# A change to a kernel

A Trainium2 kernel in raw Bass. Each change is traced through the code before it is run; then its result is given, and at the end why.

## The inputs

From the reference program:

~~~python
kernel_name = 'mk_recurrent_d1_jaxref_r8_e7a584'
_drawn_inputs = setup_inputs
def setup_inputs(seed: int=0):
    np.random.seed(seed)
    _w = jnp.asarray
    def _L0_attn_setup():
        import jax, jax.numpy as jnp
        import numpy as np
        DIM = 512
        N_HEADS = 32
        HEAD_DIM = DIM // N_HEADS
        key = jax.random.key(seed)
        k0, k1, k2, k3, k4 = jax.random.split(key, 5)
        B, T = (2, 256)
        x = jax.random.normal(k0, (B, T, DIM), dtype=jnp.float32)
        s = 1.0 / np.sqrt(DIM)
        wq = jax.random.normal(k1, (DIM, DIM), dtype=jnp.float32) * s
        wk = jax.random.normal(k2, (DIM, HEAD_DIM), dtype=jnp.float32) * s
        wv = jax.random.normal(k3, (DIM, HEAD_DIM), dtype=jnp.float32) * s
        wo = jax.random.normal(k4, (DIM, DIM), dtype=jnp.float32) * s
        return {'x': x, 'wq': wq, 'wk': wk, 'wv': wv, 'wo': wo}
    _L0_attn_in = _L0_attn_setup()
    def _L0_ffn_setup():
        import jax, jax.numpy as jnp
        import numpy as np
        THRESHOLD = 3.0
        def _ste_quant_rows(a):
            scale = jnp.max(jnp.abs(a), axis=-1, keepdims=True) / 127.0
            scale = jnp.maximum(scale, 1e-08)
            q = jnp.clip(jnp.round(a / scale), -127.0, 127.0) * scale
            return a + jax.lax.stop_gradient(q - a)
        def _linear8bit(x, W, b):
            col_max = jnp.max(jnp.abs(x), axis=tuple(range(x.ndim - 1)))
            outlier = col_max > THRESHOLD
            x_in = jnp.where(outlier, 0.0, x)
            x_out = jnp.where(outlier, x, 0.0)
            y = _ste_quant_rows(x_in) @ _ste_quant_rows(W).T
            y = y + x_out @ W.T + b
            return y
        key = jax.random.key(seed)
        k1, k2, k3, k4, k5 = jax.random.split(key, 5)
        dim1, dim2 = (512, 2048)
        x = jax.random.normal(k1, (4, 256, dim1), dtype=jnp.float32)
        W1 = jax.random.normal(k2, (dim2, dim1), dtype=jnp.float32) * 0.02
        b1 = jax.random.normal(k3, (dim2,), dtype=jnp.float32) * 0.01
        W2 = jax.random.normal(k4, (dim1, dim2), dtype=jnp.float32) * 0.02
        b2 = jax.random.normal(k5, (dim1,), dtype=jnp.float32) * 0.01
        return {'x': x, 'W1': W1, 'b1': b1, 'W2': W2, 'b2': b2}
    _L0_ffn_in = _L0_ffn_setup()
    _d = {'L0_attn_x': _L0_attn_in['x'], 'L0_attn_wq': _L0_attn_in['wq'], 'L0_attn_wk': _L0_attn_in['wk'], 'L0_attn_wv': _L0_attn_in['wv'], 'L0_attn_wo': _L0_attn_in['wo'], 'L0_ffn_W1': _L0_ffn_in['W1'], 'L0_ffn_b1': _L0_ffn_in['b1'], 'L0_ffn_W2': _L0_ffn_in['W2'], 'L0_ffn_b2': _L0_ffn_in['b2']}
    _x0 = _d['L0_attn_x']
    _d['L0_attn_x'] = jax.random.normal(jax.random.fold_in(jax.random.key(seed), 1), (4, 512, 512), dtype=_x0.dtype)
    del _x0
    return _d
def setup_inputs(seed=0):
    import zlib
    import numpy as np
    out = dict(_drawn_inputs(seed))
    spreads = {}
    factors = {'L0_ffn_b1': 64.0, 'L0_ffn_b2': 62.185}
    for name, (base, spread) in spreads.items():
        noise = np.random.default_rng([zlib.crc32(name.encode()), seed]).standard_normal(out[name].shape)
        drawn = base * np.exp(spread * noise) if base else spread * noise
        out[name] = jnp.asarray(drawn.astype(out[name].dtype))
    for name, factor in factors.items():
        out[name] = (out[name] * factor).astype(out[name].dtype)
    return out
~~~

## The kernel

This version passes the check below. Parts that the changes do not touch are left out, as marked.

~~~python
from contextlib import ExitStack
import concourse.bass as bass
from concourse import mybir
ALU = mybir.AluOpType
ACT = mybir.ActivationFunctionType
AX_X = mybir.AxisListType.X
F32 = mybir.dt.float32
F32R = mybir.dt.float32r
BF16 = mybir.dt.bfloat16
P = 128
BANK = 512
LN_EPS = 1e-5
# ... lines 13 to 16 left out
NEG = -1e30
def block_layernorm_attention_ffn(nc, x, wq, wk, wv, wo, W1, b1, W2, b2, out):
    B, T, D = x.shape
    HD = wk.shape[1]
    H = D // HD
    F = W1.shape[0]
    N = B * T
    KT = D // P
    NT = N // P
    QT = T // P
    FT = F // P
    HPF = P // HD
    U = B * KT
    NPAIR = HPF // 2
# ... lines 31 to 36 left out
    SPILL = 7
    h_d = nc.dram_tensor("h_scratch", (SPILL, P, N), F32, kind="Internal").ap()
    w2t_d = nc.dram_tensor("w2t_scratch", (FT, P, D), F32, kind="Internal").ap()
    with ExitStack() as whole:
        def sem(name):
            return whole.enter_context(nc.semaphore(name))
        def sb_in(ctx):
            return lambda name, shape, dt=F32: ctx.enter_context(nc.sbuf_tensor(name, shape, dt))
        sb = sb_in(whole)
        ps = whole.enter_context(nc.psum_tensor("ps", [P, 8, BANK], F32))
# ... lines 47 to 51 left out
        magic_row = sb("magic_row", [P, D])
        inlier_row = sb("inlier_row", [P, D])
# ... lines 54 to 57 left out
        sa = sb_in(attn_ctx)
        woh = sa("woh", [P, KT, D], F32R)
        wol = sa("wol", [P, KT, D], F32R)
# ... lines 61 to 90 left out
        s_x = [sem(f"x_loaded{g}") for g in range(B)]
# ... lines 92 to 121 left out
        with nc.Block() as block:
            @block.sync
            def _(sp):
# ... lines 125 to 144 left out
                sp.wait_ge(s_xns, 16 * B)
            @block.gpsimd
            def _(pool):
                steps = [0]
                def step(ins):
                    steps[0] += 1
                    ins.then_inc(s_pool, 1)
# ... lines 152 to 156 left out
                step(nc.gpsimd.affine_select(out=ident[:, :], in_=ident[:, :], compare_op=ALU.is_equal, fill=0.0,
                                             base=0, pattern=[[-1, P]], channel_multiplier=1))
                nc.gpsimd.tensor_copy(ident_b[:, :], ident[:, :]).then_inc(s_const, 1)
                step(nc.gpsimd.memset(hidden_mask[:, :, :], 0.0))
                nc.gpsimd.affine_select(out=hidden_mask[:, :, :], in_=hidden_mask[:, :, :], compare_op=ALU.is_ge,
                                        fill=NEG, base=0, pattern=[[0, 2], [-1, P]],
                                        channel_multiplier=1).then_inc(s_const, 1)
# ... lines 164 to 170 left out
                for n, lo, size, v in bands:
                    step(nc.gpsimd.memset(band[:, :], v))
                    step(nc.gpsimd.affine_select(out=band[:, :], in_=band[:, :], compare_op=ALU.is_ge,
                                                 fill=0.0, base=-lo, pattern=[[0, 1]], channel_multiplier=1))
                    step(nc.gpsimd.affine_select(out=band[:, :], in_=band[:, :], compare_op=ALU.is_ge,
                                                 fill=0.0, base=lo + size - 1, pattern=[[0, 1]],
                                                 channel_multiplier=-1))
# ... lines 178 to 181 left out
            def _(act):
# ... lines 183 to 186 left out
                def high(use, dst):
                    n = a_at[use]
                    act.wait_ge(s_pa, n + 1)
                    nc.scalar.copy(dst, ps[:, n % 8, :]).then_inc(s_pah, 1)
                deviation(0)
                act.wait_ge(s_wload["wkv"], 16 * 7)
                nc.scalar.copy(wkvh[:, :, :], wkv_in[:, :, :]).then_inc(s_wh, 1)
                act.wait_ge(s_wload["wq"], 16)
                nc.scalar.copy(wqh[:, :, :], w_in[:, :, :]).then_inc(s_wh, 1)
                for g in range(B):
# ... lines 197 to 207 left out
                    nc.scalar.copy(kvh[:, :].bitcast(F32R), ps[:, n % 8, :]).then_inc(s_pah, 1)
# ... lines 209 to 211 left out
                nc.scalar.copy(woh[:, :, :], w_in[:, :, :]).then_inc(s_wh, 1)
            @block.vector
            def _(dve):
                steps = [0]
                def step(ins):
                    steps[0] += 1
                    ins.then_inc(s_dve, 1)
                    dve.wait_ge(s_dve, steps[0])
                def layernorm(g):
                    r = slice(QT * g, QT * (g + 1))
                    dve.wait_ge(s_x[g], 16)
                    for i in range(QT * g, QT * (g + 1)):
                        last = nc.vector.bn_stats(bnst[:, i, :], xa[:, i, :])
                    step(last)
                    for i in range(QT * g, QT * (g + 1)):
                        last = nc.vector.bn_aggr(mv[:, i, :], bnst[:, i, :])
# ... lines 228 to 232 left out
                    step(nc.vector.tensor_tensor(nt_[:, r], nt_[:, r], ve[:, r], ALU.mult))
                    step(nc.vector.tensor_scalar(nt_[:, r], nt_[:, r], -0.5, 1.5, ALU.mult, ALU.add))
                    step(nc.vector.tensor_tensor(rstd[:, r], rstd[:, r], nt_[:, r], ALU.mult))
                    for i in range(QT * g, QT * (g + 1)):
                        last = nc.vector.tensor_scalar(xa[:, i, :], xa[:, i, :], mv[:, i, 0:1], rstd[:, i:i + 1],
                                                       ALU.subtract, ALU.mult)
                    last.then_inc(s_xn, 1)
                def weight_low(dst, src, hi, n):
                    dve.wait_ge(s_wh, n)
                    nc.vector.tensor_tensor(dst, src, hi.bitcast(F32), ALU.subtract).then_inc(s_wl, 1)
                def low(use, dst, hi):
                    n = a_at[use]
                    dve.wait_ge(s_pah, high_at[use] + 1)
                    nc.vector.tensor_tensor(dst, ps[:, n % 8, :], hi.bitcast(F32), ALU.subtract).then_inc(s_paf, 1)
                high_at = {use: n for n, use in enumerate(u for u in a_order if u[0] in ("t", "kv", "q"))}
# ... lines 248 to 250 left out
                for g in range(B):
                    if g + 1 < B:
                        layernorm(g + 1)
                    for k in range(KT):
                        n = a_at[("t", g, k)]
                        dve.wait_ge(s_pah, high_at[("t", g, k)] + 1)
                        nc.vector.tensor_reduce(colmax[:, k, g:g + 1], ps[:, n % 8, :], AX_X, ALU.max,
# ... lines 258 to 266 left out
                    step(nc.vector.tensor_tensor(kvl[:, :], kvf[:, :], kvh[:, :], ALU.subtract))
                    for p in range(2):
                        step(nc.vector.tensor_scalar(km[:, g, p, :], kvh[:, :], cols[:, p:p + 1], None, ALU.mult))
                        step(nc.vector.scalar_tensor_tensor(out=km[:, g, p, :], in0=kvl[:, :],
                                                            scalar=cols[:, 2 + p:3 + p],
                                                            in1=km[:, g, p, :].bitcast(F32),
                                                            op0=ALU.mult, op1=ALU.add))
                        ins = nc.vector.tensor_scalar(ks[:, g, p, :], km[:, g, p, :].bitcast(F32),
                                                      cols[:, 4 + p:5 + p], None, ALU.add)
                    ins.then_inc(s_paf, 1)
                    for k in range(KT):
                        low(("q", g, k), big_l[:, k, T * g:T * (g + 1)], big_h[:, k, T * g:T * (g + 1)])
                    n = a_at[("v", g, 0)]
                    dve.wait_ge(s_pa, n + 1)
                    nc.vector.tensor_copy(vones[:, g, :, 0:HD],
                                          ps[:, n % 8, :].rearrange("p (j c) -> p j c", c=P)[:, :, P - HD:P]
# ... lines 283 to 285 left out
                nc.vector.tensor_copy(b1_col[:, :], ps[:, n % 8, 0:FT]).then_inc(s_paf, 1)
                step(nc.vector.tensor_reduce(colm[:, :], colmax[:, :, :], AX_X, ALU.max))
                step(nc.vector.tensor_scalar(magc[:, :], colm[:, :], THRESHOLD, MAGIC, ALU.is_le, ALU.mult))
                for k in range(KT):
                    last = nc.vector.tensor_scalar(diag[:, k, :], ident_b[:, :], magc[:, k:k + 1], None, ALU.mult)
                last.then_inc(s_magc, 1)
                n = a_at[("magic", 0, 0)]
                dve.wait_ge(s_pa, n + 1)
                step(nc.vector.tensor_copy(magic_row[:, :], ps[:, n % 8, :]))
                step(nc.vector.tensor_scalar(inlier_row[:, :], magic_row[:, :], 0.0, None, ALU.is_gt))
                weight_low(wol[:, :, :], w_in[:, :, :], woh[:, :, :], 3)
            @block.tensor
            def _(pe):
                pe.wait_ge(s_const, N_CONST)
                def bank(use):
                    n = a_at[use]
                    if n >= 8:
                        pe.wait_ge(s_paf, n - 7)
                    return ps[:, n % 8, :]
                def three(dst, lh, ll, rh, rl):
                    for k in range(KT):
                        nc.tensor.matmul(dst, lh(k), rh(k), start=(k == 0), stop=False)
                        nc.tensor.matmul(dst, lh(k), rl(k), start=False, stop=False)
                        last = nc.tensor.matmul(dst, ll(k), rh(k), start=False, stop=(k == KT - 1))
                    return last
                for g in range(B):
                    pe.wait_ge(s_xn, g + 1)
                    for k in range(KT):
                        dst = bank(("t", g, k))
                        for j in range(QT):
                            last = nc.tensor.transpose(dst[:, P * j:P * (j + 1)],
                                                       xa[:, QT * g + j, P * k:P * (k + 1)], ident[:, :])
                        last.then_inc(s_pa, 1)
# ... lines 319 to 324 left out
                    for f in range(KT):
                        dst = bank(("q", g, f))
                        c = slice(P * f, P * (f + 1))
                        last = three(dst, lambda k: wqh[:, k, c], lambda k: wql[:, k, c],
# ... lines 329 to 331 left out
                    for j in range(QT):
                        last = nc.tensor.transpose(dst[:, P * j:P * (j + 1)], kvf[:, P * j:P * (j + 1)], ident[:, :])
                        if j == QT - 2:
                            last.then_inc(s_qkv, 1)
                    last.then_inc(s_pa, 1)
# ... lines 337 to 339 left out
                dst = bank(("magic", 0, 0))
                pe.wait_ge(s_magc, 1)
                for k in range(KT):
                    last = nc.tensor.matmul(dst[:, P * k:P * (k + 1)], ones_b[:, :], diag[:, k, :],
                                            start=True, stop=True)
                last.then_inc(s_pa, 1)
        prep.close()
        stack = [sa(f"stack{i}", [P, NPAIR, T], F32R) for i in range(3)]
        NP_ = NPAIR * sum(T - P * k for k in range(QT))
        probs = sa("probs", [P, NP_])
        P_OFF = [NPAIR * sum(T - P * j for j in range(k)) for k in range(QT)]
        rowmax = sa("rowmax", [P, 2, QT, HPF])
        mh = sa("mh", [HPF, T], F32R)
        ml = sa("ml", [HPF, T], F32R)
        ta = sa("ta", [P, T // 32, 32])
# ... lines 355 to 368 stand in the diff
                 (2, 0, 2), (2, 2, 2), (3, 0, 4)]
        NB = len(BANKS)
        KT_END = [4, 8, 10, 11]
        s_z = sem("stacks_zeroed")
        s_sq = [sem(f"stack_queries{i}") for i in range(3)]
        s_sm = [sem(f"stack_maxima{i}") for i in range(3)]
        s_max = sem("max_scores_full")
        s_red = sem("max_reduced")
        s_st = sem("scores_full")
        s_exp = sem("exp_done")
        s_msk = sem("probs_masked")
        s_pv = sem("pv_done")
        s_pvf = sem("pv_bank_taken")
        s_ah = sem("attended_high")
        s_al = sem("attended_low")
        s_mf = sem("misc_full")
        s_xst = sem("x_scale_step")
        s_mh = sem("maxima_high")
        s_ml = sem("maxima_low")
        s_ob = sem("projected_evicted")
        s_obs = [sem(f"projected_stored{i}") for i in range(2)]
        s_xl = sem("xn_tile_loaded")
        s_xm = sem("x_inliers_ready")
        s_xt = sem("x_scaled_ready")
        s_xr = sem("x_rounded_ready")
        s_xe = sem("x_quantized_ready")
        s_xes = sem("x_quantized_stored")
# ... lines 396 to 420 stand in the diff
            def evict(act, b, j):
                n = misc_at[("o", b, j)]
                i = QT * b + j
# ... lines 424 to 430 stand in the diff
                    dve.wait_ge(s_xe, i)
                nc.vector.tensor_reduce(xs[:, 0:1], xm[:, :], AX_X, ALU.max,
                                        apply_absolute_value=True).then_inc(s_xst, 1)
                dve.wait_ge(s_xst, 3 * i + 1)
                nc.vector.tensor_scalar(xs[:, 1:2], xs[:, 0:1], 1.0 / QMAX, SCALE_MIN, ALU.mult,
                                        ALU.max).then_inc(s_xst, 1)
                dve.wait_ge(s_xst, 3 * i + 2)
                nc.vector.reciprocal(xs[:, 0:1], xs[:, 1:2]).then_inc(s_xst, 1)
                dve.wait_ge(s_xst, 3 * i + 3)
                nc.vector.scalar_tensor_tensor(out=xm[:, :], in0=xi[:, :], scalar=xs[:, 0:1], in1=magic_row[:, :],
                                               op0=ALU.mult, op1=ALU.add).then_inc(s_xt, 1)
            @block.sync
            def _(sp):
                def queries(u):
                    b, f = divmod(u, KT)
                    if u >= 3:
                        sp.wait_ge(s_st, 2 * NB * (u - 2))
                    tok = slice(T * b, T * (b + 1))
                    for hp in range(NPAIR):
                        src = slice(2 * HD * hp, 2 * HD * (hp + 1))
                        for n, part in enumerate((big_h, big_l, big_h)):
                            sp.dma_start(stack[u % 3][2 * HD * n:2 * HD * (n + 1), hp, :].bitcast(F32),
                                         part[src, f, tok].bitcast(F32)).then_inc(s_sq[u % 3], 16)
                def maxima(u):
                    sp.wait_ge(s_mh, u + 1)
                    sp.wait_ge(s_ml, u + 1)
                    for n, part in enumerate((mh, ml)):
                        r = 6 * HD + 2 * n
                        sp.dma_start(stack[u % 3][r:r + 2, :, :].bitcast(F32),
                                     part[:, :].bitcast(F32)).then_inc(s_sm[u % 3], 16)
                sp.wait_ge(s_z, 3)
                queries(0)
# ... lines 463 to 482 stand in the diff
                for i in range(2):
                    sp.wait_ge(s_obs[i], 16 * NT // 2)
                sp.wait_ge(s_xes, 16 * NT)
            @block.gpsimd
# ... lines 487 to 512 stand in the diff
                    u, s_ = scored(g)
                    if 0 <= u < U and s_ < 2 * NB:
                        n = 2 * NB * u + s_
                        p, i = divmod(s_, NB)
                        kt, h0, nh = BANKS[i]
                        w = T - P * kt
                        act.wait_ge(s_st, n + 1)
# ... lines 520 to 532 stand in the diff
                        nc.scalar.mul(xq[:, :], xm[:, :], xs[:, 1:2]).then_inc(s_xe, 1)
                    if maximized(g, 2) >= 0:
                        u = maximized(g, 2)
                        n = misc_at[("m", u, 0)]
# ... lines 537 to 545 stand in the diff
                def step(ins, wait=True):
                    steps[0] += 1
                    ins.then_inc(s_d2, 1)
                    if wait:
                        dve.wait_ge(s_d2, steps[0])
                def normalize(u, part):
                    if part == 0:
                        dve.wait_ge(s_pv, pv_count(u, 0, QT - 1))
# ... lines 554 to 564 stand in the diff
                        step(nc.vector.reciprocal(rec[:, 1, :], tb[:, :, HD]))
                        for p, t in ((0, ta), (1, tb)):
                            r = rec[:, p, :].rearrange("p (a o) -> p a o", o=1).broadcast_to([P, T // 32, HD])
                            step(nc.vector.tensor_tensor(tn[:, :, HD * p:HD * (p + 1)], t[:, :, 0:HD], r,
                                                         ALU.mult), False)
                    if part == 3:
                        dve.wait_ge(s_d2, 5 * u + 4)
                        step(nc.vector.transpose(ta[:, :, :].rearrange("p a b -> p (a b)"),
# ... lines 573 to 580 stand in the diff
                        hp, m = divmod(c, 6)
                        qt, p0, npar = PIECES[m]
                        w = P * (qt + 1)
# ... lines 584 to 602 stand in the diff
                def max_piece(u, c):
                    hp, m = divmod(c, 6)
                    qt, p0, npar = PIECES[m]
                    n = CH * u + c
# ... lines 607 to 615 stand in the diff
                                     start=False, stop=True).then_inc(s_max, 1)
                def scores(u, s):
                    p, i = divmod(s, NB)
                    kt, h0, nh = BANKS[i]
                    w = T - P * kt
# ... lines 621 to 661 stand in the diff
                    for qt in range(QT):
                        last = nc.tensor.transpose(dst[0:HPF, P * qt:P * (qt + 1)], rowmax[:, u % 2, qt, :],
                                                   ident[:, :])
                    last.then_inc(s_mf, 1)
                for g in range(STEPS):
                    if g < CH * U:
                        max_piece(*divmod(g, CH))
                    if maximized(g, 1) >= 0:
                        maxima(maximized(g, 1))
                    u, s_ = scored(g)
# ... lines 672 to 680 stand in the diff
        ffn = ExitStack()
        sf = sb_in(ffn)
        ON = FT - SPILL
        h_on = sf("h_on", [P, ON, N])
        absmax = sf("absmax", [P, N])
        w1_scale = sf("w1_scale", [P, FT])
        w2_scale = sf("w2_scale", [P, KT])
        magic2 = sf("magic2", [P, FT])
        one = ExitStack()
        s1 = sb_in(one)
        xe = [s1(f"xe{i}", [P, D]) for i in range(2)]
        w1n = [s1(f"w1n{i}", [P, D]) for i in range(2)]
        w1t = [s1(f"w1t{i}", [P, D]) for i in range(2)]
        w1h = [s1(f"w1h{i}", [P, KT, P], F32R) for i in range(2)]
        w1l = [s1(f"w1l{i}", [P, KT, P], F32R) for i in range(2)]
# ... lines 696 to 725 left out
        for f in range(FT):
            for c in range(NC):
                if f == 0 and c + 1 < NC:
                    aux += [("x", QT * (c + 1) + i) for i in range(QT)]
                if c == 1:
                    aux.append(("w2", f))
                if c == 2 and f + 1 < FT:
                    aux.append(("w1", f + 1))
        aux_at = {use: n for n, use in enumerate(aux)}
        with nc.Block() as block:
# ... lines 736 to 743 left out
            def _(sp):
# ... lines 745 to 753 left out
                for i in range(NT):
# ... lines 755 to 758 left out
                for f in range(FT):
                    if f + 2 < FT:
                        load_w1(f + 2)
                    j, part = divmod(f, KT)
                    sp.wait_ge(s_w2ev, f + 1)
                    sp.dma_start(w2t_d[KT * part:KT * (part + 1), :, P * j:P * (j + 1)].rearrange("q p o -> p q o"),
                                 w2e[f % 2][:, :].rearrange("p (q o) -> p q o", q=KT)).then_inc(s_w2st_d[f % 2], 16)
                    if part == KT - 1 and j + 1 < KT:
# ... lines 767 to 774 left out
            def _(pool):
                nc.gpsimd.memset(absmax[:, :], 0.0).then_inc(s_acc, 1)
                def round_w1(f):
                    pool.wait_ge(s_w1m, f + 1)
                    nc.gpsimd.tensor_tensor(w1t[f % 2][:, :], w1t[f % 2][:, :], magic_row[:, :],
                                            ALU.subtract).then_inc(s_w1r, 1)
# ... lines 781 to 785 left out
            def _(act):
                def high_w1(f):
# ... lines 788 to 791 left out
                    nc.scalar.copy(w1h[f % 2][:, :, :].rearrange("p k f -> p (k f)"),
                                   ps[:, 4 + n % 4, :]).then_inc(s_w1hi, 1)
                def high_x(i):
                    n = aux_at[("x", i)]
                    act.wait_ge(s_aux, n + 1)
                    nc.scalar.copy(big_h[:, :, P * i:P * (i + 1)],
                                   ps[:, 4 + n % 4, :].rearrange("p (k t) -> p k t", k=KT)).then_inc(s_xh, 1)
# ... lines 799 to 801 left out
                for f in range(FT):
                    for c in range(NC):
# ... lines 804 to 812 left out
                        if c == 1:
# ... lines 814 to 817 left out
                            nc.scalar.copy(w2e[f % 2][:, :], ps[:, 4 + n % 4, :]).then_inc(s_w2ev, 1)
# ... lines 819 to 824 left out
            def _(dve):
                def scale_w1(f):
# ... lines 827 to 837 left out
                    nc.vector.scalar_tensor_tensor(out=w1t[f % 2][:, :], in0=w1n[f % 2][:, :], scalar=cst[:, 1:2],
                                                   in1=magic_row[:, :], op0=ALU.mult, op1=ALU.add).then_inc(s_w1m, 1)
                def low_w1(f):
                    n = aux_at[("w1", f)]
                    dve.wait_ge(s_w1hi, f + 1)
                    nc.vector.tensor_tensor(w1l[f % 2][:, :, :].rearrange("p k f -> p (k f)"), ps[:, 4 + n % 4, :],
                                            w1h[f % 2][:, :, :].rearrange("p k f -> p (k f)").bitcast(F32),
                                            ALU.subtract).then_inc(s_w1lo, 1)
                def low_x(i):
                    n = aux_at[("x", i)]
                    dve.wait_ge(s_xh, i + 1)
                    nc.vector.tensor_tensor(big_l[:, :, P * i:P * (i + 1)],
                                            ps[:, 4 + n % 4, :].rearrange("p (k t) -> p k t", k=KT),
                                            big_h[:, :, P * i:P * (i + 1)].bitcast(F32),
                                            ALU.subtract).then_inc(s_xlo, 1)
                def scale_w2(j):
# ... lines 854 to 862 left out
                    nc.vector.tensor_scalar(w2n[:, :], w2n[:, :], cst[:, 3:4], None, ALU.mult).then_inc(s_w2s, 1)
                def feature_max(f):
# ... lines 865 to 868 left out
                    nc.vector.tensor_scalar(magic2[:, f:f + 1], inl2[:, f:f + 1], THRESHOLD, MAGIC, ALU.is_le,
                                            ALU.mult).then_inc(s_c2, 1)
# ... lines 871 to 899 left out
            def _(pe):
                def aux_bank(use):
                    n = aux_at[use]
                    if n >= 4:
                        kind, i = aux[n - 4]
                        pe.wait_ge({"x": s_xlo, "w1": s_w1lo, "w2": s_w2ev}[kind], i + 1)
                    return ps[:, 4 + n % 4, :]
                def transpose_x(i):
                    dst = aux_bank(("x", i))
                    pe.wait_ge(s_xel[i % 2], 16 * (i // 2 + 1))
                    for k in range(KT):
                        last = nc.tensor.transpose(dst[:, P * k:P * (k + 1)], xe[i % 2][:, P * k:P * (k + 1)],
                                                   ident[:, :])
                    last.then_inc(s_aux, 1)
                def transpose_w1(f):
                    dst = aux_bank(("w1", f))
                    pe.wait_ge(s_w1r, f + 1)
                    for k in range(KT):
                        last = nc.tensor.transpose(dst[:, P * k:P * (k + 1)], w1t[f % 2][:, P * k:P * (k + 1)],
                                                   ident[:, :])
                    last.then_inc(s_aux, 1)
                def transpose_w2(f):
                    j, part = divmod(f, KT)
                    dst = aux_bank(("w2", f))
                    pe.wait_ge(s_w2s, j + 1)
                    for q in range(KT):
                        c = P * (KT * part + q)
                        last = nc.tensor.transpose(dst[:, P * q:P * (q + 1)], w2n[:, c:c + P], ident[:, :])
                    last.then_inc(s_aux, 1)
# ... lines 929 to 931 left out
                for f in range(FT):
                    pe.wait_ge(s_w1lo, f + 1)
                    for c in range(NC):
# ... lines 935 to 947 left out
                        for k in range(KT):
                            nc.tensor.matmul(dst, w1h[f % 2][:, k, :], big_h[:, k, t], start=(k == 0), stop=False)
                            nc.tensor.matmul(dst, w1h[f % 2][:, k, :], big_l[:, k, t], start=False, stop=False)
                            last = nc.tensor.matmul(dst, w1l[f % 2][:, k, :], big_h[:, k, t], start=False,
                                                    stop=(k == KT - 1))
                        last.then_inc(s_hb, 1)
# ... lines 954 to 1003 left out
        with nc.Block() as block:
            @block.sync
            def _(sp):
# ... lines 1007 to 1045 left out
                for i in range(2):
                    sp.wait_ge(s_out[i], 16 * NT // 2)
# ... lines 1048 to 1064 left out
            def _(act):
                for g in range(QT + 1):
                    act.wait_ge(s_bc, g + 1)
                    if g == 0:
                        nc.scalar.copy(w2_row[:, :], ps[:, 7, :]).then_inc(s_rr, 1)
                    else:
                        nc.scalar.copy(rec_row[:, BANK * (g - 1):BANK * g], ps[:, 3 + g, :]).then_inc(s_rr, 1)
                for m in range(M2):
# ... lines 1073 to 1075 left out
                    nc.scalar.copy(w2h[m % 2], w2f[m % 2][:, :]).then_inc(s_v3, 1)
                    act.wait_ge(s_q2, m + 1)
                    nc.scalar.copy(hqh[m % 2], hq[m % 2][:, :]).then_inc(s_q3, 1)
# ... lines 1079 to 1085 left out
            def _(dve):
                def diagonals(n, src):
                    for j in range(QT):
                        last = nc.vector.tensor_scalar(diag2[:, n % 2, j, :], ident[:, :], src[:, j:j + 1], None,
                                                       ALU.mult)
                    last.then_inc(s_dg, 1)
# ... lines 1092 to 1108 left out
                def quantize_w2(m):
# ... lines 1110 to 1113 left out
                    nc.vector.tensor_scalar(w2f[m % 2][:, :], w2f[m % 2][:, :], magic2[:, f:f + 1],
                                            magic2[:, f:f + 1], ALU.add, ALU.subtract).then_inc(s_v2, 1)
                def quantize_h(m):
# ... lines 1117 to 1119 left out
                    if m in load_at:
                        n = load_at[m]
                        dve.wait_ge(s_hl[n % 2], 16 * (n // 2 + 1))
                        src = hl_[n % 2][:, :]
                    else:
                        src = h_on[:, f - SPILL, t]
                    if m >= 2:
                        dve.wait_ge(s_q4, m - 1)
                    nc.vector.tensor_tensor(hq[m % 2][:, :], src, rec_row[:, t], ALU.mult).then_inc(s_q1, 1)
                    dve.wait_ge(s_q1, m + 1)
                    nc.vector.tensor_scalar(hq[m % 2][:, :], hq[m % 2][:, :], magic2[:, f:f + 1],
                                            magic2[:, f:f + 1], ALU.add, ALU.subtract).then_inc(s_q2, 1)
# ... lines 1132 to 1168 left out
            def _(pe):
                def spread(n):
                    pe.wait_ge(s_dg, n + 1)
                    for j in range(QT):
                        last = nc.tensor.matmul(ps[:, 7 if n == 0 else 3 + n, P * j:P * (j + 1)], ones_f[:, :],
                                                diag2[:, n % 2, j, :], start=True, stop=True)
                    last.then_inc(s_bc, 1)
                for g in range(NC):
                    for j in range(QT):
                        c = BANK * g + P * j
                        last = nc.tensor.transpose(ps[:, g, P * j:P * (j + 1)], absmax[:, c:c + P], ident[:, :])
# ... lines 1180 to 1186 left out
                for m in range(M2):
# ... lines 1188 to 1190 left out
                    for i in range(HT):
# ... lines 1192 to 1196 left out
                        last = nc.tensor.matmul(ps[:, i, :], hql[m % 2][:, t], w2h[m % 2], start=False,
# ... lines 1198 to 1204 left out
def kernel(**inputs):
# ... lines 1206 to 1211 left out
    for name in _INS:
        a = _np.ascontiguousarray(inputs[name])
        arrays[f"in_{name}_dram"] = a
        args.append(nc.dram_tensor(f"in_{name}_dram", a.shape, _mybir.dt.from_np(a.dtype), kind="ExternalInput").ap())
    for i, (shape, dtype) in enumerate(_OUTS):
        dt = _mybir.dt.from_np(_np.dtype(dtype))
        args.append(nc.dram_tensor(f"out_{i}_dram", shape, dt, kind="ExternalOutput").ap())
# ... lines 1219 to 1222 left out
~~~

## The check

Each version is built for the chip and then run in the instruction-level simulator with its race detector on. The run must end, and the outputs must be finite and agree with the reference within bounds. A version can fail by a data race, a semaphore race, a deadlock, NaN or inf, wrong values, a read of memory that it has not written, or a refusal by the build. The simulator fills memory that was never written with NaN and refuses most reads of bytes that still belong to an earlier tile.

## Change 1, to the kernel above

~~~diff
--- before.py
+++ after.py
@@ -355,14 +355,16 @@
         tb = sa("tb", [P, T // 32, 32])
         tn = sa("tn", [P, T // 32, 32])
         rec = sa("rec", [P, 2, T // 32])
-        at_h = sa("at_h", [P, KT, T], F32R)
-        at_l = sa("at_l", [P, KT, T], F32R)
+        SLOTS = KT + 1
+        at_h = sa("at_h", [P, SLOTS, T], F32R)
+        at_l = sa("at_l", [P, SLOTS, T], F32R)
         ob = sa("ob", [P, 2, D])
         xi = sa("xi", [P, D])
         xm = sa("xm", [P, D])
         xq = sa("xq", [P, D])
         xs = sa("xs", [P, 3])
-        MAXB, STB, PVB, MISCB = (0, 1), (2, 3), (4, 5), (6, 7)
+        MAXB, STB, PVB, MISCB = (0, 1, 2), (3, 4, 5), 6, 7
+        NMAX, NST = len(MAXB), len(STB)
         CH = 24
         PIECES = [(0, 0, 2), (1, 0, 2), (2, 0, 1), (2, 1, 1), (3, 0, 1), (3, 1, 1)]
         BANKS = [(0, 0, 1), (0, 1, 1), (0, 2, 1), (0, 3, 1), (1, 0, 1), (1, 1, 1), (1, 2, 1), (1, 3, 1),
@@ -396,25 +398,40 @@
         s_d2 = sem("dve_step_attention")
         LAG = 9
         STEPS = CH * (U + 2) + LAG
-        PV_AT = {6: (0, 0), 10: (0, 1), 13: (0, 2), 14: (0, 3), 17: (1, 0), 21: (1, 1), 23: (1, 2), 25: (1, 3)}
-        PROJECT_AT = {10: 0, 13: 1, 16: 2, 19: 3}
-        NORM_AT = {1: 0, 2: 1, 3: 2, 4: 3, 6: 4}
-        def scored(g, after=0):
-            t = g - CH - LAG - after
-            return divmod(t, CH) if 0 <= t < CH * (U + 1) else (-1, -1)
+        PV_AT = {8: (0, 0), 12: (0, 1), 15: (0, 2), 16: (0, 3), 19: (1, 0), 23: (1, 1), 26: (1, 2), 27: (1, 3)}
+        NORM_AT = {17: 0, 28: 1, 29: 2, 30: 3, 33: 4}
+        HIGH_AT = 32
+        XLOAD_AT, XMASK_AT, XSCALE_AT, XROUND_AT, XBACK_AT, XSTORE_AT = -2, 14, 18, 22, 27, 29
+        T0 = CH + 11
+        PROJECT_AT = {t + T0: divmod(n, KT) for n, t in enumerate(
+            [0, 1, 2, 3, 9, 11, 13, 15, 17, 19, 21, 23, 33, 35, 37, 39])}
+        PROJECT_LAST = {n + T0: divmod(n, KT) for n in range(QT * KT)}
+        def scored(g):
+            t = g - CH - LAG
+            return divmod(t, CH) if 0 <= t < CH * U else (-1, -1)
+        def unit_at(g, at):
+            t = g - CH - LAG - at
+            return t // CH if t % CH == 0 and 0 <= t < CH * U else -1
         def maximized(g, after):
             t = g - after
             return t // CH - 1 if t > 0 and t % CH == 0 and t // CH <= U else -1
         def projected(g, after=0):
-            u, s_ = scored(g, after)
-            return (u // KT - 1, PROJECT_AT[s_]) if u > 0 and u % KT == 0 and s_ in PROJECT_AT else (-1, -1)
+            for b in range(B):
+                t = g - after - CH - LAG - CH * (KT * (b + 1) - 1)
+                table = PROJECT_AT if b + 1 < B else PROJECT_LAST
+                if t in table:
+                    return (b, *table[t])
+            return (-1, -1, -1)
         misc = []
         for g in range(STEPS):
             if maximized(g, 1) >= 0:
                 misc.append(("m", maximized(g, 1), 0))
-            if projected(g)[0] >= 0:
-                misc.append(("o", *projected(g)))
+            b, j, k = projected(g)
+            if b >= 0 and k == 0:
+                misc.append(("o", b, j))
         misc_at = {use: n for n, use in enumerate(misc)}
+        def bank_of(use):
+            return MAXB[use[2] - 1] if use[0] == "o" and use[1] == B - 1 and use[2] else MISCB
         def pv_count(u, p, kt):
             return 8 * u + 4 * p + kt + 1
         with nc.Block() as block:
@@ -424,7 +441,7 @@
                 act.wait_ge(s_mf, n + 1)
                 if i >= 2:
                     act.wait_ge(s_obs[i % 2], 16 * (i // 2))
-                nc.scalar.copy(ob[:, i % 2, :], ps[:, MISCB[n % 2], :]).then_inc(s_ob, 1)
+                nc.scalar.copy(ob[:, i % 2, :], ps[:, bank_of(("o", b, j)), :]).then_inc(s_ob, 1)
             def quantize_x(dve, i):
                 dve.wait_ge(s_xm, i + 1)
                 if i:
@@ -463,20 +480,22 @@
                 queries(1)
                 queries(2)
                 for g in range(STEPS):
-                    u, s_ = scored(g)
-                    if s_ == 0 and u < NT:
+                    u = unit_at(g, XLOAD_AT)
+                    if u >= 0:
                         if u:
                             sp.wait_ge(s_xt, u)
                         sp.dma_start(xi[:, :], xn_d[P * u:P * (u + 1), :]).then_inc(s_xl, 16)
-                    if s_ == 23 and u + 3 < U:
-                        queries(u + 3)
-                    if s_ == 21 and u < NT:
+                    u = unit_at(g, XSTORE_AT)
+                    if u >= 0:
                         sp.wait_ge(s_xe, u + 1)
                         sp.dma_start(xe_d[P * u:P * (u + 1), :], xq[:, :]).then_inc(s_xes, 16)
+                    u = unit_at(g, 2 * NB + 1)
+                    if 0 <= u < U - 3:
+                        queries(u + 3)
                     if maximized(g, 3) >= 0:
                         maxima(maximized(g, 3))
-                    b, j = projected(g, 2)
-                    if b >= 0:
+                    b, j, k = projected(g, 2)
+                    if b >= 0 and k == KT - 1:
                         n = QT * b + j
                         sp.wait_ge(s_ob, n + 1)
                         sp.dma_start(so_d[P * n:P * (n + 1), :], ob[:, n % 2, :]).then_inc(s_obs[n % 2], 16)
@@ -487,26 +506,30 @@
             def _(pool):
                 for i in range(3):
                     nc.gpsimd.memset(stack[i][:, :, :].bitcast(F32), 0.0).then_inc(s_z, 1)
-                for u in range(U):
-                    for p in range(2):
-                        for kt in range(QT):
-                            if p == 0 and kt == 1:
-                                pool.wait_ge(s_xl, 16 * (u + 1))
-                                if u:
-                                    pool.wait_ge(s_xe, u)
-                                nc.gpsimd.tensor_tensor(xm[:, :], xi[:, :], inlier_row[:, :],
-                                                        ALU.mult).then_inc(s_xm, 1)
-                            if p == 1 and kt == 1:
-                                pool.wait_ge(s_xt, u + 1)
-                                nc.gpsimd.tensor_tensor(xm[:, :], xm[:, :], magic_row[:, :],
-                                                        ALU.subtract).then_inc(s_xr, 1)
-                            pool.wait_ge(s_exp, 2 * NB * u + NB * p + KT_END[kt])
-                            w = T - P * kt
-                            d = probs[:, P_OFF[kt]:P_OFF[kt] + NPAIR * w].rearrange(
-                                "p (h q) -> p h q", h=NPAIR)[:, :, 0:P]
-                            nc.gpsimd.affine_select(out=d, in_=d, compare_op=ALU.is_ge, fill=0.0, base=0,
-                                                    pattern=[[0, NPAIR], [1, P]],
-                                                    channel_multiplier=-1).then_inc(s_msk, 1)
+                for g in range(STEPS):
+                    u = unit_at(g, XMASK_AT)
+                    if u >= 0:
+                        pool.wait_ge(s_xl, 16 * (u + 1))
+                        if u:
+                            pool.wait_ge(s_xe, u)
+                        nc.gpsimd.tensor_tensor(xm[:, :], xi[:, :], inlier_row[:, :],
+                                                ALU.mult).then_inc(s_xm, 1)
+                    u = unit_at(g, XROUND_AT)
+                    if u >= 0:
+                        pool.wait_ge(s_xt, u + 1)
+                        nc.gpsimd.tensor_tensor(xm[:, :], xm[:, :], magic_row[:, :],
+                                                ALU.subtract).then_inc(s_xr, 1)
+                    u, s_ = scored(g)
+                    p, i = divmod(s_, NB)
+                    if u >= 0 and s_ < 2 * NB and i + 1 in KT_END:
+                        kt = KT_END.index(i + 1)
+                        pool.wait_ge(s_exp, 2 * NB * u + NB * p + KT_END[kt])
+                        w = T - P * kt
+                        d = probs[:, P_OFF[kt]:P_OFF[kt] + NPAIR * w].rearrange(
+                            "p (h q) -> p h q", h=NPAIR)[:, :, 0:P]
+                        nc.gpsimd.affine_select(out=d, in_=d, compare_op=ALU.is_ge, fill=0.0, base=0,
+                                                pattern=[[0, NPAIR], [1, P]],
+                                                channel_multiplier=-1).then_inc(s_msk, 1)
             @block.scalar
             def _(act):
                 for g in range(STEPS):
@@ -520,13 +543,17 @@
                         if 2 * u + p >= 1:
                             act.wait_ge(s_pv, pv_count(u, p, kt) - 4)
                         o = P_OFF[kt] + h0 * w
-                        nc.scalar.activation(probs[:, o:o + nh * w], ps[:, STB[n % 2], 0:nh * w],
+                        nc.scalar.activation(probs[:, o:o + nh * w], ps[:, STB[n % NST], 0:nh * w],
                                              ACT.Exp).then_inc(s_exp, 1)
-                    if s_ == 5 and u:
-                        act.wait_ge(s_d2, 5 * u)
-                        nc.scalar.copy(at_h[:, (u - 1) % KT, :],
+                    u = unit_at(g, HIGH_AT)
+                    if u >= 0:
+                        act.wait_ge(s_d2, 5 * (u + 1))
+                        if u >= SLOTS:
+                            act.wait_ge(s_mf, misc_at[("o", (u - SLOTS) // KT, QT - 1)] + 1)
+                        nc.scalar.copy(at_h[:, u % SLOTS, :],
                                        ta[:, :, :].rearrange("p a b -> p (a b)")).then_inc(s_ah, 1)
-                    if s_ == 20 and u < NT:
+                    u = unit_at(g, XBACK_AT)
+                    if u >= 0:
                         act.wait_ge(s_xr, u + 1)
                         if u:
                             act.wait_ge(s_xes, 16 * u)
@@ -537,9 +564,10 @@
                         act.wait_ge(s_mf, n + 1)
                         if u:
                             act.wait_ge(s_sm[(u - 1) % 3], 32 * ((u - 1) // 3 + 1))
-                        nc.scalar.copy(mh[:, :], ps[0:HPF, MISCB[n % 2], :]).then_inc(s_mh, 1)
-                    if projected(g, 1)[0] >= 0:
-                        evict(act, *projected(g, 1))
+                        nc.scalar.copy(mh[:, :], ps[0:HPF, MISCB, :]).then_inc(s_mh, 1)
+                    b, j, k = projected(g, 1)
+                    if b >= 0 and k == KT - 1:
+                        evict(act, b, j)
             @block.vector
             def _(dve):
                 steps = [0]
@@ -554,11 +582,11 @@
                         if u:
                             dve.wait_ge(s_al, u)
                         nc.vector.transpose(ta[:, :, :].rearrange("p a b -> p (a b)"),
-                                            ps[:, PVB[0], :]).then_inc(s_pvf, 1)
+                                            ps[:, PVB, :]).then_inc(s_pvf, 1)
                     if part == 1:
                         dve.wait_ge(s_pv, pv_count(u, 1, QT - 1))
                         nc.vector.transpose(tb[:, :, :].rearrange("p a b -> p (a b)"),
-                                            ps[:, PVB[1], :]).then_inc(s_pvf, 1)
+                                            ps[:, PVB, :]).then_inc(s_pvf, 1)
                     if part == 2:
                         dve.wait_ge(s_pvf, 2 * u + 2)
                         step(nc.vector.reciprocal(rec[:, 0, :], ta[:, :, HD]), False)
@@ -573,8 +601,8 @@
                                                  tn[:, :, :].rearrange("p a b -> p (a b)")), False)
                     if part == 4:
                         dve.wait_ge(s_ah, u + 1)
-                        nc.vector.tensor_tensor(at_l[:, u % KT, :], ta[:, :, :].rearrange("p a b -> p (a b)"),
-                                                at_h[:, u % KT, :].bitcast(F32), ALU.subtract).then_inc(s_al, 1)
+                        nc.vector.tensor_tensor(at_l[:, u % SLOTS, :], ta[:, :, :].rearrange("p a b -> p (a b)"),
+                                                at_h[:, u % SLOTS, :].bitcast(F32), ALU.subtract).then_inc(s_al, 1)
                 for g in range(STEPS):
                     if g < CH * U:
                         u, c = divmod(g, CH)
@@ -584,19 +612,18 @@
                         if c == 0 and u >= 2:
                             dve.wait_ge(s_mf, misc_at[("m", u - 2, 0)] + 1)
                         dve.wait_ge(s_max, g + 1)
-                        src = ps[:, MAXB[g % 2], 0:npar * w].rearrange("p (a k) -> p a k", a=npar)
+                        src = ps[:, MAXB[g % NMAX], 0:npar * w].rearrange("p (a k) -> p a k", a=npar)
                         dst = rowmax[:, u % 2, qt, :].rearrange("p (a h) -> p a h", a=2)[:, p0:p0 + npar, hp]
                         nc.vector.tensor_reduce(dst, src, AX_X, ALU.max).then_inc(s_red, 1)
-                    u, s_ = scored(g)
-                    if s_ in NORM_AT and u:
-                        normalize(u - 1, NORM_AT[s_])
-                    if s_ == 12 and u < NT:
-                        quantize_x(dve, u)
+                    for at, part in NORM_AT.items():
+                        if unit_at(g, at) >= 0:
+                            normalize(unit_at(g, at), part)
+                    if unit_at(g, XSCALE_AT) >= 0:
+                        quantize_x(dve, unit_at(g, XSCALE_AT))
                     if maximized(g, 3) >= 0:
                         u = maximized(g, 3)
-                        n = misc_at[("m", u, 0)]
                         dve.wait_ge(s_mh, u + 1)
-                        nc.vector.tensor_tensor(ml[:, :], ps[0:HPF, MISCB[n % 2], :], mh[:, :].bitcast(F32),
+                        nc.vector.tensor_tensor(ml[:, :], ps[0:HPF, MISCB, :], mh[:, :].bitcast(F32),
                                                 ALU.subtract).then_inc(s_ml, 1)
             @block.tensor
             def _(pe):
@@ -607,9 +634,9 @@
                     w = P * (qt + 1)
                     if c == 0:
                         pe.wait_ge(s_sq[u % 3], 16 * 3 * NPAIR * (u // 3 + 1))
-                    if n >= 2:
-                        pe.wait_ge(s_red, n - 1)
-                    dst = ps[:, MAXB[n % 2], 0:npar * w].rearrange("p (a k) -> p a k", a=npar)
+                    if n >= NMAX:
+                        pe.wait_ge(s_red, n - NMAX + 1)
+                    dst = ps[:, MAXB[n % NMAX], 0:npar * w].rearrange("p (a k) -> p a k", a=npar)
                     nc.tensor.matmul(dst, stack[u % 3][:, hp, P * qt:P * (qt + 1)],
                                      km[:, u // KT, p0:p0 + npar, 0:w], start=True, stop=False)
                     nc.tensor.matmul(dst[:, :, w - P:w], ident_b[:, :], hidden_mask[:, 0:npar, :],
@@ -621,41 +648,47 @@
                     n = 2 * NB * u + s
                     if s == 0:
                         pe.wait_ge(s_sm[u % 3], 32 * (u // 3 + 1))
-                    if n >= 2:
-                        pe.wait_ge(s_exp, n - 1)
-                    ins = nc.tensor.matmul(ps[:, STB[n % 2], 0:nh * w].rearrange("p (h q) -> p h q", h=nh),
+                    if n >= NST:
+                        pe.wait_ge(s_exp, n - NST + 1)
+                    ins = nc.tensor.matmul(ps[:, STB[n % NST], 0:nh * w].rearrange("p (h q) -> p h q", h=nh),
                                            ks[:, u // KT, p, P * kt:P * (kt + 1)],
                                            stack[u % 3][:, h0:h0 + nh, P * kt:T], start=True, stop=True)
                     ins.then_inc(s_st, 1)
                 def pv(u, p, kt):
-                    if kt == 0 and u:
-                        pe.wait_ge(s_pvf, 2 * (u - 1) + p + 1)
+                    if kt == 0 and 2 * u + p:
+                        pe.wait_ge(s_pvf, 2 * u + p)
                     pe.wait_ge(s_msk, pv_count(u, p, kt))
                     w = T - P * kt
                     for j in range(NPAIR):
                         o = P_OFF[kt] + j * w
-                        ins = nc.tensor.matmul(ps[32 * j:32 * j + 32, PVB[p], P * kt:T],
+                        ins = nc.tensor.matmul(ps[32 * j:32 * j + 32, PVB, P * kt:T],
                                                vones[:, u // KT, kt, :], probs[:, o:o + w],
                                                start=(kt == 0), stop=(kt == QT - 1))
                     ins.then_inc(s_pv, 1)
                 def misc_bank(use):
-                    n = misc_at[use]
-                    if n >= 2:
-                        kind, i, j = misc[n - 2]
+                    before = [o for o in misc[:misc_at[use]] if bank_of(o) == bank_of(use)]
+                    if before:
+                        kind, i, j = before[-1]
                         if kind == "m":
                             pe.wait_ge(s_ml, i + 1)
                         else:
                             pe.wait_ge(s_ob, QT * i + j + 1)
-                    return ps[:, MISCB[n % 2], :]
-                def project(b, j):
-                    pe.wait_ge(s_al, KT * (b + 1))
-                    dst = misc_bank(("o", b, j))
-                    for k in range(KT):
-                        c = slice(P * j, P * (j + 1))
-                        nc.tensor.matmul(dst, at_h[:, k, c], woh[:, k, :], start=(k == 0), stop=False)
-                        nc.tensor.matmul(dst, at_h[:, k, c], wol[:, k, :], start=False, stop=False)
-                        last = nc.tensor.matmul(dst, at_l[:, k, c], woh[:, k, :], start=False, stop=(k == KT - 1))
-                    last.then_inc(s_mf, 1)
+                    return ps[:, bank_of(use), :]
+                def project(b, j, k):
+                    dst = ps[:, bank_of(("o", b, j)), :]
+                    if k == 0:
+                        misc_bank(("o", b, j))
+                        if j == 0:
+                            pe.wait_ge(s_al, KT * (b + 1))
+                        if b == B - 1 and j == 1:
+                            pe.wait_ge(s_red, CH * U)
+                    c = slice(P * j, P * (j + 1))
+                    slot = (KT * b + k) % SLOTS
+                    nc.tensor.matmul(dst, at_h[:, slot, c], woh[:, k, :], start=(k == 0), stop=False)
+                    nc.tensor.matmul(dst, at_h[:, slot, c], wol[:, k, :], start=False, stop=False)
+                    last = nc.tensor.matmul(dst, at_l[:, slot, c], woh[:, k, :], start=False, stop=(k == KT - 1))
+                    if k == KT - 1:
+                        last.then_inc(s_mf, 1)
                 def maxima(u):
                     pe.wait_ge(s_red, CH * (u + 1))
                     dst = misc_bank(("m", u, 0))
@@ -672,9 +705,8 @@
                     if 0 <= u < U and s_ < 2 * NB:
                         scores(u, s_)
                     for at, (p, kt) in PV_AT.items():
-                        u, s_ = scored(g, at)
-                        if s_ == 0 and u < U:
-                            pv(u, p, kt)
+                        if unit_at(g, at) >= 0:
+                            pv(unit_at(g, at), p, kt)
                     if projected(g)[0] >= 0:
                         project(*projected(g))
         attn_ctx.close()
~~~

### Trace

1. Hunks in order.
- H1: `at_h`, `at_l` grow to `SLOTS = 5`. Banks become `MAXB` 0-2, `STB` 3-5, `PVB` 6, `MISCB` 7.
- H2: new step tables, `unit_at`, a per-k `projected`, `bank_of`.
- H3: `evict` reads `bank_of`.
- H4: SP steps for x load, x store, `queries`, `ob` store.
- H5: the Pool loop is rewritten per step.
- H6, H7: ACT uses `n % NST`, `HIGH_AT` with a new `s_mf` wait, `XBACK_AT`, one `MISCB`.
- H8-H10: DVE uses one `PVB`, `u % SLOTS`, `g % NMAX`.
- H11, H12: PE rotation waits, `pv` wait, `misc_bank`, `project(b, j, k)`.
- H13: `pv` called through `unit_at`.

2. Constants. B=4, T=512, KT=4, QT=4, NT=16, U=16, NPAIR=4, NB=11, CH=24, STEPS=441, T0=35. Let S(u)=33+24u, so `unit_at(g, at)` gives u at g=S(u)+at. The latest case is S(15)+33=426, below 441. `maximized(g, a)` gives u at g=24(u+1)+a = S(u)-9+a. SBUF grows by 2 x 2 KiB per partition; the total cannot be formed.

3. Projection steps. The base is S(4b+3). For b<3 the offsets are j0: 35-38, j1: 44,46,48,50, j2: 52-58, j3: 68-74. PE `maxima` fall at base+16, +40, +64, +88. Does one land inside an open group in bank 7? Groups span 35-38, 44-50, 52-58 and 68-74; 40 and 64 lie between them. For b=3, base is 393 and steps run 428-443. STEPS ends at 440, so does anything drop? n=12 is g=440, so (3,3,0) is issued, and n=13,14,15 at g=441-443 are never reached. `STEPS = CH * (U + 2) + LAG` is a context line: 24*18+9=441, unchanged. Base check: t = g-24-9-24*15 = g-393; keys of `PROJECT_LAST` are 35..50; g=428..443. `range(441)` stops at 440, t=47. So for b=3, j=3 only k=0 is issued.

4. Consequence of step 3. `("o",3,3)` enters `misc`, as k==0 at g=440. Its `last.then_inc(s_mf, 1)` needs `k == KT - 1` and is never issued. ACT `evict` uses `projected(g, 1)` with k=3: j=2,k=3 is n=11, g=439, evicted at g=440; j=3 would need g=444. SP uses `projected(g, 2)`: j=2 needs g=441, out of range; j=3 needs 445. So tiles n=14 and n=15 are never stored; j=1 (n=7, g=435) is stored at 437. Stores issued: tiles 0-13, seven per parity, so each `s_obs[i]` reaches 112. SP then runs `sp.wait_ge(s_obs[i], 16 * NT // 2)`, which is 128. No printed line adds the missing 16. SP waits for ever, provided the run gets that far.

5. Is this count consistent with the passing code? There the last projection was u=16, s_=19: g=33+384+19=436, stored at 438, inside 441. The old tables fit and the new one overruns by five steps. Remaining question: does an earlier fault come first?

6. Build-time lookups. `misc_at[("o", (u - SLOTS) // KT, QT - 1)]` for u=5..15 uses b=0..2, all present. `evict(3,2)` finds its key. In Pool, `divmod(-1, 11)` is guarded by `u >= 0`. `unit_at(g,-2)` gives u=0 at g=31. No lookup fails.

7. `at_h` slots. ACT writes unit u at S(u)+32. Unit 4 takes slot 4, free. Unit 5 takes slot 0 at S(5)+32 = S(3)+80 and waits for (o,0,3), finished at S(3)+74 on PE. Could that be a cycle? PE at +74 needs earlier evicts only, at ACT +59 and maxima at DVE +66. The wait is met. Unit 8 takes slot 3, last read by b=0; same wait value form, met. Unit 9 takes slot 4, read by b=1: (9-5)//4=1. `at_l` follows `s_ah`, so DVE inherits the order. `project` waits `s_al >= 4(b+1)`, issued by DVE at base+33, ahead of 35. Slots closed.

8. One PV bank. `pv(u,1,0)` at +19 waits `s_pvf >= 2u+1`, the DVE transpose at +17, which waits `pv(u,0,3)` at +16. `pv(u+1,0,0)` at +32 waits 2u+2, the transpose at +28 after `pv(u,1,3)` at +27. Part 0 waits `s_al >= u`, from S(u-1)+33 = S(u)+9. Each wait points to an earlier step.

9. `probs`. Exp of (p,kt) waits for the previous half's `pv` of that kt. For p=1 the kt groups start at s=11,15,19,21; pv(0,kt) is at 8,12,15,16. For p=0 of u+1 they start at 24,28,32,34; pv(1,kt) is at 19,23,26,27. Masks are at s=3,7,9,10 and 14,18,20,21, each ahead of its pv. PE `scores` n waits exp n-3, three steps back. No cycle.

10. x chain. Load at -2 waits `s_xt >= u`, set by DVE at S(u-1)+18. Mask at 14 waits `s_xe >= u`, ACT at S(u-1)+27 = S(u)+3. Scale 18, round 22, back 27, store 29 follow in order; back waits the previous store. `xs` is rewritten only after `dve.wait_ge(s_xe, i)`. All sixteen stores fall in range, the last at 422, so `s_xes` reaches 256.

11. Bank 7 handover. `misc_bank` waits on the last user of the same bank: `s_ml` after a maxima, `s_ob` after a projection. The DVE read for `ml` follows `s_mh`, so ACT and DVE do not overlap there. `s_mf` increments follow `misc` order, because groups do not straddle a maxima (step 3). For b=3, j=1,2,3 use banks 0,1,2 after `pe.wait_ge(s_red, CH * U)`; matmuls complete in program order on TensorE, per the Trainium skill, "TensorE: Matmul & The Clock Gate". `evict` of tile i waits for the store of i-2: tile 14 waits tile 12, stored at 433. Met.

12. `queries(u+3)` at S(u)+23 waits `s_st >= 22(u+1)`, done at +21. `max_piece(u+3,0)` is at 24u+72 = S(u)+39, later. SP `maxima(u)` at S(u)-6 precedes `scores(u,0)`. The rotation waits `n - NMAX + 1` and `n - NST + 1` name the previous user of the same bank. Ordered.

13. Weighing. Steps 6-12 find no race or cycle inside the loop. Step 4 is certain on every schedule: the final SP wait needs 128 and the semaphores stop at 112. The unwritten rows of `so_d` would be read only in a later block, which the stuck SP queue should keep from running. The (3,3) group left without `stop` in bank 2 is never read; how the builder treats it is not in the printed lines. The forecast is a hang at the end of the attention block.

Verdict before the run: it deadlocks (chance of passing: 2 in 100).

### Result

The version deadlocked.

~~~text
DeadlockException: Deadlock detected!
simulate(): machine quiescent with 5 timeline(s) still parked — deadlock:
  Core 0: SP is stuck at I-1335 (EventSemaphore, just after kernel.py:501): projected_stored0 (Sem145) is 112 and must be >= 128. Everything found on this core that adds to it has run; SP I-1330 (DMACopy, kernel.py:501) is the last in program order.
  Core 0: DVE is stuck at I-6962 (EventSemaphore, just before kernel.py:860): barrier_Pool_Activation_PE_DVE_SP_release (Sem97) is 0 and must be >= 1. PL I-6967 (EventSemaphore, just before kernel.py:808) would add 4, but comes 1 instruction after I-6966, where PL is stuck; 2 more instructions would add to it.
  Core 0: PE is stuck at I-6960 (EventSemaphore, just before kernel.py:950): barrier_Pool_Activation_PE_DVE_SP_release (Sem97) is 0 and must be >= 1. PL I-6967 (EventSemaphore, just before kernel.py:808) would add 4, but comes 1 instruction after I-6966, where PL is stuck; 2 more instructions would add to it.
  Core 0: ACT is stuck at I-6958 (EventSemaphore, just before kernel.py:824): barrier_Pool_Activation_PE_DVE_SP_release (Sem97) is 0 and must be >= 1. PL I-6967 (EventSemaphore, just before kernel.py:808) would add 4, but comes 1 instruction after I-6966, where PL is stuck; 2 more instructions would add to it.
  Core 0: PL is stuck at I-6966 (EventSemaphore, just before kernel.py:808): barrier_Pool_Activation_PE_DVE_SP_gather (Sem96) is 3 and must be >= 4. SP I-6963 (Drain, just before kernel.py:784) would add 1, but comes 2 instructions after I-1335, where SP is stuck; 8 more instructions would add to it.
~~~

## Trying a fix

Steps 3 and 4 found this: `projected_stored0` (Sem145) stops at 112, short of 128, and SP I-1335 parks. `STEPS` is 441, but tile 15's store falls at g=445. A repair can supply five more steps, which finish tiles 14 and 15 on PE, ACT and SP.

~~~diff
--- before.py
+++ after.py
@@ -398,5 +398,5 @@
         s_d2 = sem("dve_step_attention")
         LAG = 9
-        STEPS = CH * (U + 2) + LAG
+        STEPS = CH * (U + 2) + LAG + 5
         PV_AT = {8: (0, 0), 12: (0, 1), 15: (0, 2), 16: (0, 3), 19: (1, 0), 23: (1, 1), 26: (1, 2), 27: (1, 3)}
         NORM_AT = {17: 0, 28: 1, 29: 2, 30: 3, 33: 4}
~~~

With 446 steps, g=441-443 complete (3,3), `evict` runs at 440 and 444, and the stores fall at 441 and 445, so both `s_obs` reach 128. The guards in `scored`, `unit_at` and `maximized` add no other work there, and `misc` already held `("o", 3, 3)`. The hang came after most of the block had run, but races, values and later blocks remain open to a fault that it hid. Chance of passing: 88 in 100.

The patched version passed the check.

The pass confirms that the closing waits are met and that no second fault lay behind the hang in this check; the patched version was not run on a chip. It is a cure and gives up no part of the change. `evict` at 440 was already inside the old range, so tile 14 lacked only its store. `STEPS` could also be formed below `PROJECT_LAST`: the last batch's base of 393, its largest key of 50, the store's lag of 2, and 1 because `range` stops short of its bound, make 446.

## Why change 1 failed

The rule comes from the code: a closing wait must be covered by the increments that the loop emits, so the bound must exceed the last step at which any engine has work, its lag included. Before the change the shorter projection table kept its last store inside the same bound. A chip would hang too: the Trainium skill, "Debugging Trainium Hangs", names unsatisfiable semaphore waits as a cause of hangs.

The trace in hindsight. Steps 3 and 4 decided it, and they hold on recount. Step 2 left the SBUF total unformed; the build accepted it. The doubt in step 13 over the group left without `stop` is settled: the build did not refuse it.

To carry over. When a change moves work to later offsets in a step-indexed schedule, compute the last step each engine needs, including the `after` lags of eviction and store, and compare it with the loop bound. Then count the increments emitted against each closing wait.
